# A change to a kernel

A Trainium2 kernel in raw Bass. Each change is traced through the code before it is run; then its result is given, and at the end why.

## The reference

~~~python
import numpy as np
import jax
import jax.numpy as jnp
def _softmax(x, axis=-1):
    return jax.nn.softmax(x, axis=axis)
def _gelu(x):
    return jax.nn.gelu(x, approximate=True)
def _silu(x):
    return jax.nn.silu(x)
def _sigmoid(x):
    return jax.nn.sigmoid(x)
def _layernorm(x, axis=-1, eps=1e-05):
    m = jnp.mean(x, axis=axis, keepdims=True)
    v = jnp.var(x, axis=axis, keepdims=True)
    return (x - m) / jnp.sqrt(v + eps)
def _scatter_add(tgt, idx, src, axis=0):
    return tgt.at[idx].add(src)
def _segment_sum(src, seg, n):
    return jax.ops.segment_sum(src, seg, n)
kernel_name = 'mk_adj_preln_d1_adj_r2_ef0f2d'
def setup_inputs(seed: int=0):
    np.random.seed(seed)
    _w = jnp.asarray
    def _rec_inputs():
        import jax
        import jax.numpy as jnp
        _gk = jax.random.key(seed)
        x = -0.0005207 + 1.001 * jax.random.normal(jax.random.fold_in(_gk, 1), (8192, 128), jnp.float32)
        _w = (1.0 + jnp.arange(8192, dtype=jnp.float32)) ** (-0.5)
        _w = _w / _w.mean()
        _pij = jnp.clip(0.000244141 * _w[:, None] * _w[None, :], 0.0, 1.0)
        _a = jax.random.uniform(jax.random.fold_in(_gk, 2), (8192, 8192)) < _pij
        _a = jnp.logical_or(_a, jnp.eye(8192, dtype=bool))
        _af = _a.astype(jnp.float32)
        _af = _af * jax.random.uniform(jax.random.fold_in(_gk, 3), (8192, 8192), jnp.float32, 0.05, 1)
        adj = _af
        return (x, adj)
    x, adj = _rec_inputs()
    def _L0_gnn_setup():
        import jax, jax.numpy as jnp
        import numpy as np
        ALPHA = 0.1
        N, F = (8192, 128)
        key = jax.random.key(seed)
        k1, k2, k3 = jax.random.split(key, 3)
        x = jax.random.normal(k1, (N, F), dtype=jnp.float32)
        adj = jax.random.uniform(k2, (N, N), dtype=jnp.float32)
        h = jax.random.normal(k3, (N, F), dtype=jnp.float32)
        return {'x': x, 'adj': adj, 'h': h}
    _L0_gnn_all = _L0_gnn_setup()
    _L0_gnn_in = {k: v for k, v in _L0_gnn_all.items() if k in ('h',)}
    del _L0_gnn_all
    return {'x': x, 'adj': adj, 'L0_gnn_h': _L0_gnn_in['h']}
def reference(x, adj, L0_gnn_h):
    import jax
    import jax.numpy as jnp
    def _L0_gnn_ref(x, adj, h):
        import jax, jax.numpy as jnp
        import numpy as np
        ALPHA = 0.1
        N, F = (8192, 128)
        return (1.0 - ALPHA) * (adj @ x) + ALPHA * h
    h = jnp.maximum(_layernorm(x, axis=-1), 0.0)
    x = x + _L0_gnn_ref(h, adj, L0_gnn_h)
    return x
_drawn_inputs = setup_inputs
def setup_inputs(seed=0):
    import zlib
    import numpy as np
    out = dict(_drawn_inputs(seed))
    spreads = {}
    factors = {}
    for name, (base, spread) in spreads.items():
        noise = np.random.default_rng([zlib.crc32(name.encode()), seed]).standard_normal(out[name].shape)
        drawn = base * np.exp(spread * noise) if base else spread * noise
        out[name] = jnp.asarray(drawn.astype(out[name].dtype))
    for name, factor in factors.items():
        out[name] = (out[name] * factor).astype(out[name].dtype)
    return out
~~~

## The kernel

This version passes the check below.

~~~python
from contextlib import ExitStack
import concourse.bass as bass
from concourse import mybir
F32 = mybir.dt.float32
F32R = mybir.dt.float32r
ALU = mybir.AluOpType
ACT = mybir.ActivationFunctionType
ALPHA = 0.1
EPS = 1e-05
P = 128
BM = 512
TILES_U = 4
SPLIT = (3, 2)
TILES_G = TILES_U * len(SPLIT)
SPLIT_G = sum(SPLIT)
LAST_SPLIT = 1
FIRST = 10
LAST = 15
RING = 8
EARLY = 4
SLOTS = 2
HALF = 4096.0
BELOW = 1.0 - 2.0 ** -13
def gnn_layer(nc, adj_t, x_t, h_t, out_t):
    GROUPS, F = x_t.shape[0], x_t.shape[1]
    BLOCKS, UNITS = adj_t.shape[0], adj_t.shape[1]
    KT = GROUPS * TILES_G
    BT = BM // P
    LAPS = UNITS // RING
    assert F == P and UNITS * TILES_U == KT and BLOCKS * BT == KT and UNITS % RING == 0 and UNITS % len(SPLIT) == 0
    PARTS = [SPLIT[u % len(SPLIT)] for u in range(UNITS)]
    PART0 = [sum(PARTS[:u]) for u in range(UNITS)]
    NSPLIT = PARTS[:-1] + [LAST_SPLIT]
    assert FIRST % SLOTS == 0
    def split_units(i, u):
        return i * UNITS + (u - FIRST)
    with ExitStack() as ctx:
        def sb(name, shape, dt=F32):
            return ctx.enter_context(nc.sbuf_tensor(name, shape, dt))
        def sem(name):
            return ctx.enter_context(nc.semaphore(name))
        x_sb = sb("x_sb", [P, KT, P])
        plain_h = sb("plain_h", [P, KT - sum(PARTS), F])
        h1_sb = sb("h1_sb", [P, sum(PARTS), F], F32R)
        h2_sb = sb("h2_sb", [P, sum(PARTS), F], F32R)
        e_sb = sb("e_sb", [P, sum(PARTS), F], F32R)
        adj_sb = sb("adj_sb", [P, RING, TILES_U, BM])
        early_h = sb("early_h", [P, EARLY * SPLIT_G, F])
        a1_sb = sb("a1_sb", [P, SLOTS, max(SPLIT), BM], F32R)
        a2_sb = sb("a2_sb", [P, SLOTS, max(SPLIT), BM], F32R)
        d_sb = sb("d_sb", [P, SLOTS, max(SPLIT), BM], F32R)
        base_sb = sb("base_sb", [P, BM])
        identity = sb("identity", [P, P])
        small_sb = sb("small_sb", [P, BM])
        out_sb = sb("out_sb", [P, BM])
        stats = sb("stats", [P, TILES_G, 6])
        mean2 = sb("mean2", [P, TILES_G])
        shift = sb("shift", [P, TILES_G])
        gap = sb("gap", [P, TILES_G])
        gap2 = sb("gap2", [P, TILES_G])
        spread = sb("spread", [P, TILES_G])
        within = sb("within", [P, TILES_G])
        var = sb("var", [P, TILES_G])
        std = sb("std", [P, TILES_G])
        rough = sb("rough", [P, TILES_G])
        square = sb("square", [P, TILES_G])
        error = sb("error", [P, TILES_G])
        rstd = sb("rstd", [P, TILES_G])
        large = ctx.enter_context(nc.psum_tensor("large", [P, BM], F32))
        small = ctx.enter_context(nc.psum_tensor("small", [P, BM], F32))
        rows = ctx.enter_context(nc.psum_tensor("rows", [P, 2 * TILES_G, F], F32))
        x_loaded = [sem(f"x_loaded{g}") for g in range(GROUPS)]
        end_loaded = sem("end_loaded")
        adj_loaded = [sem(f"adj_loaded{j}") for j in range(RING)]
        rows_ready = sem("rows_ready")
        cleared = sem("cleared")
        identity_ready = sem("identity_ready")
        base_loaded = sem("base_loaded")
        unit_used = sem("unit_used")
        ln_step = sem("ln_step")
        var_ready = sem("var_ready")
        std_ready = sem("std_ready")
        rstd_ready = sem("rstd_ready")
        scale_ready = sem("scale_ready")
        h_ready = sem("h_ready")
        h1_ready = sem("h1_ready")
        e_ready = sem("e_ready")
        h_split = sem("h_split")
        a1_ready = sem("a1_ready")
        a2_ready = sem("a2_ready")
        d_ready = sem("d_ready")
        a1_free = sem("a1_free")
        small_ready = sem("small_ready")
        small_copied = sem("small_copied")
        large_copied = sem("large_copied")
        base_summed = sem("base_summed")
        partly_summed = sem("partly_summed")
        out_ready = sem("out_ready")
        stored = sem("stored")
        block = ctx.enter_context(nc.Block())
        @block.sync
        def _(sp):
            def load_x(g):
                sp.dma_start(x_sb[:, g * TILES_G:(g + 1) * TILES_G, :], x_t[g]).then_inc(x_loaded[g], 16)
            def load_unit(i, u):
                sp.dma_start(adj_sb[:, u % RING, :, :], adj_t[i, u]).then_inc(adj_loaded[u % RING], 16)
            def load_base(i):
                sp.dma_start(base_sb[:, :], h_t[i]).then_inc(base_loaded, 16)
            x_ahead = {0: [1], 1: [2, 3], 2: [4], 3: [5], 4: [6], 5: [7]}
            load_x(0)
            for u in range(UNITS):
                if u >= RING:
                    sp.wait_ge(unit_used, u - RING + 1)
                load_unit(0, u)
                for g in x_ahead.get(u, []):
                    load_x(g)
            load_base(0)
            def load_block_unit(i, u):
                sp.wait_ge(unit_used, i * UNITS + (u - RING + 1))
                load_unit(i, u)
                if u == RING + 4:
                    sp.wait_ge(out_ready, i)
                    load_base(i)
            with sp.Fori(1, BLOCKS - 1) as i:
                for u in range(UNITS):
                    load_block_unit(i, u)
            for u in range(UNITS - 1):
                load_block_unit(BLOCKS - 1, u)
            sp.wait_ge(unit_used, BLOCKS * UNITS - RING)
            half = TILES_U // 2
            for at, loaded in ((0, adj_loaded[(UNITS - 1) % RING]), (half, end_loaded)):
                sp.dma_start(adj_sb[:, (UNITS - 1) % RING, at:at + half, :],
                             adj_t[BLOCKS - 1, UNITS - 1, :, at:at + half, :]).then_inc(loaded, 16)
        @block.gpsimd
        def _(pool):
            nc.gpsimd.memset(identity[:, :], 0.0).then_inc(cleared, 1)
            pool.wait_ge(cleared, 1)
            nc.gpsimd.affine_select(out=identity[:, :], in_=identity[:, :], compare_op=ALU.not_equal, fill=1.0,
                                    base=0, pattern=[[-1, P]], channel_multiplier=1).then_inc(identity_ready, 1)
            for g in range(GROUPS):
                pool.wait_ge(e_ready, g + 1)
                part = e_sb[:, g * SPLIT_G:(g + 1) * SPLIT_G, :]
                nc.gpsimd.tensor_scalar(part, part.bitcast(F32), HALF, 1.0, ALU.mult, ALU.mult).then_inc(h_split, 1)
        @block.tensor
        def _(pe):
            def turn(g):
                pe.wait_ge(x_loaded[g], 16)
                if g >= 2:
                    pe.wait_ge(h_ready, g - 1)
                for k in range(TILES_G):
                    mm = nc.tensor.transpose(rows[:, g % 2 * TILES_G + k, :], x_sb[:, g * TILES_G + k, :],
                                             identity[:, :])
                mm.then_inc(rows_ready, 1)
            def stationary(u, k):
                if k >= PARTS[u]:
                    return plain_h[:, u * TILES_U - PART0[u] + k - PARTS[u], :]
                return early_h[:, PART0[u] % (EARLY * SPLIT_G) + k, :]
            def split_products(i, u, first, last):
                s, n, count = u % SLOTS, NSPLIT[u], split_units(i, u) + 1
                if first and not isinstance(i, int):
                    pe.wait_ge(small_copied, i)
                pe.wait_ge(a1_ready, count)
                for k in range(n):
                    nc.tensor.matmul(small[:, :], h1_sb[:, PART0[u] + k, :], a1_sb[:, s, k, :],
                                     start=(first and k == 0), stop=False)
                pe.wait_ge(a2_ready, count)
                for k in range(n):
                    mm = nc.tensor.matmul(small[:, :], h2_sb[:, PART0[u] + k, :], a2_sb[:, s, k, :],
                                          start=False, stop=(last and k == n - 1))
                if last:
                    mm.then_inc(small_ready, 1)
                if first and not isinstance(i, int):
                    pe.wait_ge(large_copied, i)
                pe.wait_ge(d_ready, count)
                for k in range(n):
                    mm = nc.tensor.matmul(large[:, :], e_sb[:, PART0[u] + k, :], d_sb[:, s, k, :],
                                          start=(u == 0 and k == 0), stop=False)
                    if k == 0:
                        mm.then_inc(a1_free, 1)
                return mm
            def plain_products(i, u, k0, k1=TILES_U):
                for k in range(k0, k1):
                    mm = nc.tensor.matmul(large[:, :], stationary(u, k), adj_sb[:, u % RING, k, :],
                                          start=(u == 0 and k == 0), stop=(u == UNITS - 1 and k == TILES_U - 1))
                return mm
            def mixed_unit(i, u, first, last):
                loaded = (adj_loaded[u % RING], i * (16 * LAPS) + 16 * (u // RING + 1))
                if first or last:
                    split_products(i, u, first, last)
                    pe.wait_ge(*loaded)
                    mm = plain_products(i, u, NSPLIT[u])
                else:
                    pe.wait_ge(*loaded)
                    plain_products(i, u, NSPLIT[u])
                    mm = split_products(i, u, first, last)
                mm.then_inc(unit_used, 1)
            pe.wait_ge(identity_ready, 1)
            turn(0)
            turn(1)
            for u in range(UNITS):
                if 2 <= u + 1 < GROUPS:
                    turn(u + 1)
                if u % len(SPLIT) == 0:
                    pe.wait_ge(h_ready, u // len(SPLIT) + 1)
                if u < FIRST:
                    pe.wait_ge(adj_loaded[u % RING], 16 * (u // RING + 1))
                    plain_products(0, u, 0).then_inc(unit_used, 1)
                else:
                    if u % len(SPLIT) == 0:
                        pe.wait_ge(h_split, u // len(SPLIT) + 1)
                    mixed_unit(0, u, u == FIRST, u == UNITS - 1)
            with pe.Fori(1, BLOCKS - 1) as i:
                for u in range(UNITS):
                    mixed_unit(i, u, u == 0, u == UNITS - 1)
            pe.wait_ge(small_copied, BLOCKS - 1)
            pe.wait_ge(large_copied, BLOCKS - 1)
            for u in range(LAST):
                mixed_unit(BLOCKS - 1, u, u == 0, u == LAST - 1)
            for u in range(LAST, UNITS):
                pe.wait_ge(adj_loaded[u % RING], (BLOCKS - 1) * (16 * LAPS) + 16 * (u // RING + 1))
                if u < UNITS - 1:
                    plain_products(BLOCKS - 1, u, 0).then_inc(unit_used, 1)
            plain_products(BLOCKS - 1, UNITS - 1, 0, TILES_U // 2)
            pe.wait_ge(end_loaded, 16)
            plain_products(BLOCKS - 1, UNITS - 1, TILES_U // 2).then_inc(unit_used, 1)
        @block.scalar
        def _(act):
            def deviation(g):
                act.wait_ge(var_ready, g + 1)
                nc.scalar.activation(std[:, :], var[:, :], ACT.Sqrt).then_inc(std_ready, 1)
            def normalise(g):
                act.wait_ge(scale_ready, g + 1)
                for k in range(TILES_G):
                    j, t = k // TILES_U, k % TILES_U
                    if t < SPLIT[j]:
                        tile = early_h[:, bass.ds(g % EARLY * SPLIT_G + sum(SPLIT[:j]) + t, 1), :]
                    else:
                        at = j * TILES_U - sum(SPLIT[:j + 1]) + t
                        tile = plain_h[:, bass.ds(g * (TILES_G - SPLIT_G) + at, 1), :]
                    last = nc.scalar.activation(tile, rows[:, bass.ds(g % 2 * TILES_G + k, 1), :], ACT.Relu,
                                                scale=rstd[:, k:k + 1], bias=shift[:, k:k + 1])
                last.then_inc(h_ready, 1)
            def leading_h(g):
                act.wait_ge(h_ready, g + 1)
                nc.scalar.activation(h1_sb[:, bass.ds(g * SPLIT_G, SPLIT_G), :],
                                     early_h[:, bass.ds(g % EARLY * SPLIT_G, SPLIT_G), :], ACT.Copy,
                                     scale=BELOW / HALF).then_inc(h1_ready, 1)
            deviation(0)
            normalise(0)
            with act.Fori(1, EARLY) as g:
                deviation(g)
                leading_h(g - 1)
                normalise(g)
            with act.Fori(EARLY, GROUPS) as g:
                deviation(g)
                leading_h(g - 1)
                act.wait_ge(unit_used, (g - EARLY + 1) * len(SPLIT))
                normalise(g)
            leading_h(GROUPS - 1)
            def copy_small(i):
                act.wait_ge(small_ready, i)
                nc.scalar.activation(small_sb[:, :], small[:, :], ACT.Copy,
                                     scale=(1.0 - ALPHA) * (HALF + 1.0)).then_inc(small_copied, 1)
            def copy_large(i):
                act.wait_ge(unit_used, i * UNITS)
                nc.scalar.activation(out_sb[:, :], large[:, :], ACT.Copy,
                                     scale=1.0 - ALPHA).then_inc(large_copied, 1)
            def store(i):
                act.wait_ge(out_ready, i)
                act.dma_start(out_t[i - 1], out_sb[:, :]).then_inc(stored, 16)
            def leading_part(i, u):
                s, n = u % SLOTS, NSPLIT[u]
                act.wait_ge(adj_loaded[u % RING], i * (16 * LAPS) + 16 * (u // RING + 1))
                act.wait_ge(a1_free, split_units(i, u) + 1)
                nc.scalar.activation(a1_sb[:, s, 0:n, :], adj_sb[:, u % RING, 0:n, :],
                                     ACT.Copy, scale=BELOW).then_inc(a1_ready, 1)
            def rest(i, u):
                if u == 0:
                    copy_small(i)
                if u == 1:
                    copy_large(i)
                if u == 8:
                    store(i)
                if u == UNITS - 1:
                    act.wait_ge(stored, i * 16)
            for u in range(FIRST, UNITS):
                leading_part(0, u)
            with act.Fori(1, BLOCKS - 1) as i:
                for u in range(UNITS):
                    leading_part(i, u)
                    rest(i, u)
            for u in range(UNITS):
                if u < LAST:
                    leading_part(BLOCKS - 1, u)
                rest(BLOCKS - 1, u)
            copy_small(BLOCKS)
            store(BLOCKS)
            act.wait_ge(stored, 16 * BLOCKS)
        @block.vector
        def _(dve):
            dve.sem_inc(a1_free, SLOTS)
            def normalisation(g):
                STEPS = 6
                dve.wait_ge(rows_ready, g + 1)
                for k in range(TILES_G):
                    last = nc.vector.bn_stats(stats[:, k, :], rows[:, bass.ds(g % 2 * TILES_G + k, 1), :])
                last.then_inc(ln_step, 1)
                dve.wait_ge(ln_step, g * STEPS + 1)
                nc.vector.tensor_tensor(gap[:, :], stats[:, :, 1], stats[:, :, 4], ALU.subtract)
                nc.vector.tensor_tensor(spread[:, :], stats[:, :, 2], stats[:, :, 5], ALU.add)
                nc.vector.tensor_tensor(mean2[:, :], stats[:, :, 1], stats[:, :, 4],
                                        ALU.add).then_inc(ln_step, 1)
                dve.wait_ge(ln_step, g * STEPS + 2)
                nc.vector.tensor_scalar(within[:, :], spread[:, :], 1.0 / F, EPS, ALU.mult, ALU.add)
                nc.vector.scalar_tensor_tensor(gap2[:, :], gap[:, :], 0.25, gap[:, :],
                                               ALU.mult, ALU.mult).then_inc(ln_step, 1)
                dve.wait_ge(ln_step, g * STEPS + 3)
                nc.vector.tensor_tensor(var[:, :], within[:, :], gap2[:, :], ALU.add).then_inc(var_ready, 1)
                dve.wait_ge(std_ready, g + 1)
                nc.vector.reciprocal(rough[:, :], std[:, :]).then_inc(ln_step, 1)
                dve.wait_ge(ln_step, g * STEPS + 4)
                nc.vector.tensor_tensor(square[:, :], rough[:, :], rough[:, :], ALU.mult).then_inc(ln_step, 1)
                dve.wait_ge(ln_step, g * STEPS + 5)
                nc.vector.scalar_tensor_tensor(error[:, :], square[:, :], -0.5, var[:, :],
                                               ALU.mult, ALU.mult).then_inc(ln_step, 1)
                dve.wait_ge(ln_step, g * STEPS + 6)
                if not isinstance(g, int):
                    dve.wait_ge(h_ready, g)
                nc.vector.scalar_tensor_tensor(rstd[:, :], error[:, :], 1.5, rough[:, :],
                                               ALU.add, ALU.mult).then_inc(rstd_ready, 1)
                dve.wait_ge(rstd_ready, g + 1)
                nc.vector.scalar_tensor_tensor(shift[:, :], mean2[:, :], -0.5, rstd[:, :],
                                               ALU.mult, ALU.mult).then_inc(scale_ready, 1)
            def trailing_h(g):
                dve.wait_ge(h1_ready, g + 1)
                part = bass.ds(g * SPLIT_G, SPLIT_G)
                h1 = h1_sb[:, part, :].bitcast(F32)
                h = early_h[:, bass.ds(g % EARLY * SPLIT_G, SPLIT_G), :]
                nc.vector.scalar_tensor_tensor(h2_sb[:, part, :], h1, -HALF, h, ALU.mult, ALU.add)
                nc.vector.scalar_tensor_tensor(e_sb[:, part, :], h1, -(HALF + 1.0), h,
                                               ALU.mult, ALU.add).then_inc(e_ready, 1)
            normalisation(0)
            with dve.Fori(1, GROUPS) as g:
                normalisation(g)
                trailing_h(g - 1)
            trailing_h(GROUPS - 1)
            def base(i):
                dve.wait_ge(base_loaded, i * 16 + 16)
                nc.vector.scalar_tensor_tensor(base_sb[:, :], base_sb[:, :], ALPHA, x_sb[:, bass.ds(i * BT, BT), :],
                                               ALU.mult, ALU.add).then_inc(base_summed, 1)
            def finish(i, at_end=False):
                dve.wait_ge(base_summed, i)
                dve.wait_ge(small_copied, i)
                nc.vector.tensor_tensor(base_sb[:, :], base_sb[:, :], small_sb[:, :],
                                        ALU.add).then_inc(partly_summed, 1)
                dve.wait_ge(partly_summed, i)
                if at_end:
                    dve.wait_ge(unit_used, BLOCKS * UNITS)
                    nc.vector.scalar_tensor_tensor(out_sb[:, :], large[:, :], 1.0 - ALPHA, base_sb[:, :],
                                                   ALU.mult, ALU.add).then_inc(out_ready, 1)
                    return
                dve.wait_ge(large_copied, i)
                nc.vector.tensor_tensor(out_sb[:, :], out_sb[:, :], base_sb[:, :],
                                        ALU.add).then_inc(out_ready, 1)
            def trailing_parts(i, u):
                s, n, count = u % SLOTS, NSPLIT[u], split_units(i, u) + 1
                a = adj_sb[:, u % RING, 0:n, :]
                a1 = a1_sb[:, s, 0:n, :].bitcast(F32)
                dve.wait_ge(a1_ready, count)
                if not (isinstance(i, int) and i == 0 and u < FIRST + SLOTS):
                    dve.wait_ge(unit_used, i * UNITS + (u - SLOTS + 1))
                nc.vector.tensor_tensor(a2_sb[:, s, 0:n, :], a, a1, ALU.subtract).then_inc(a2_ready, 1)
                nc.vector.scalar_tensor_tensor(d_sb[:, s, 0:n, :], a1, 1.0 + 1.0 / HALF, a,
                                               ALU.mult, ALU.subtract).then_inc(d_ready, 1)
            for u in range(FIRST, UNITS):
                trailing_parts(0, u)
            base(0)
            with dve.Fori(1, BLOCKS - 1) as i:
                for u in range(UNITS):
                    trailing_parts(i, u)
                    if u == 2:
                        finish(i)
                    if u == 12:
                        base(i)
            for u in range(LAST):
                trailing_parts(BLOCKS - 1, u)
                if u == 2:
                    finish(BLOCKS - 1)
                if u == 12:
                    base(BLOCKS - 1)
            finish(BLOCKS, at_end=True)
def kernel(x, adj, L0_gnn_h):
    import numpy as np
    import concourse.bacc as bacc
    from concourse.bass_utils import run_bass_kernel_spmd
    x, adj, h = (np.asarray(a) for a in (x, adj, L0_gnn_h))
    N, F = x.shape
    blocks, units = N // BM, N // (P * TILES_U)
    def transposed(a, rows):
        return np.ascontiguousarray(a.reshape(-1, rows, F).transpose(0, 2, 1))
    arrays = {
        "adj_t": np.ascontiguousarray(adj.reshape(blocks, BM, units, TILES_U, P).transpose(0, 2, 4, 3, 1)),
        "x_t": transposed(x, TILES_G * P),
        "h_t": transposed(h, BM),
    }
    nc = bacc.Bacc("TRN2", target_bir_lowering=False, num_devices=1,
                   dynamic_dma_scratch_size=1024)
    args = [nc.dram_tensor(name, a.shape, F32, kind="ExternalInput").ap() for name, a in arrays.items()]
    out = nc.dram_tensor("out_t", (blocks, F, BM), F32, kind="ExternalOutput").ap()
    gnn_layer(nc, *args, out)
    r = run_bass_kernel_spmd(nc, [arrays], core_ids=[0])
    return np.ascontiguousarray(r.results[0]["out_t"].transpose(0, 2, 1).reshape(N, F))
~~~

## The check

Each version is built for the chip and then run in the instruction-level simulator with its race detector on. The run must end, and the outputs must be finite and agree with the reference within bounds. A version can fail by a data race, a semaphore race, a deadlock, NaN or inf, wrong values, a read of memory that it has not written, or a refusal by the build. The simulator fills memory that was never written with NaN and refuses most reads of bytes that still belong to an earlier tile.

## Change 1, to the kernel above

~~~diff
--- before.py
+++ after.py
@@ -13,7 +13,7 @@
 SPLIT = (3, 2)
 TILES_G = TILES_U * len(SPLIT)
 SPLIT_G = sum(SPLIT)
-LAST_SPLIT = 1
+FEWER = {10:2,14:2}
 FIRST = 10
 LAST = 15
 RING = 8
@@ -30,7 +30,7 @@
     assert F == P and UNITS * TILES_U == KT and BLOCKS * BT == KT and UNITS % RING == 0 and UNITS % len(SPLIT) == 0
     PARTS = [SPLIT[u % len(SPLIT)] for u in range(UNITS)]
     PART0 = [sum(PARTS[:u]) for u in range(UNITS)]
-    NSPLIT = PARTS[:-1] + [LAST_SPLIT]
+    NSPLIT = [FEWER.get(u, n) for u, n in enumerate(PARTS)]
     assert FIRST % SLOTS == 0
     def split_units(i, u):
         return i * UNITS + (u - FIRST)
@@ -69,6 +69,7 @@
         large = ctx.enter_context(nc.psum_tensor("large", [P, BM], F32))
         small = ctx.enter_context(nc.psum_tensor("small", [P, BM], F32))
         rows = ctx.enter_context(nc.psum_tensor("rows", [P, 2 * TILES_G, F], F32))
+        begin_loaded = sem("begin_loaded")
         x_loaded = [sem(f"x_loaded{g}") for g in range(GROUPS)]
         end_loaded = sem("end_loaded")
         adj_loaded = [sem(f"adj_loaded{j}") for j in range(RING)]
@@ -107,7 +108,9 @@
             def load_base(i):
                 sp.dma_start(base_sb[:, :], h_t[i]).then_inc(base_loaded, 16)
             x_ahead = {0: [1], 1: [2, 3], 2: [4], 3: [5], 4: [6], 5: [7]}
-            load_x(0)
+            half = TILES_G // 2
+            sp.dma_start(x_sb[:, 0:half, :], x_t[0, :, 0:half * P]).then_inc(begin_loaded, 16)
+            sp.dma_start(x_sb[:, half:TILES_G, :], x_t[0, :, half * P:TILES_G * P]).then_inc(x_loaded[0], 16)
             for u in range(UNITS):
                 if u >= RING:
                     sp.wait_ge(unit_used, u - RING + 1)
@@ -144,13 +147,16 @@
         @block.tensor
         def _(pe):
             def turn(g):
-                pe.wait_ge(x_loaded[g], 16)
+                pe.wait_ge(begin_loaded if g == 0 else x_loaded[g], 16)
                 if g >= 2:
-                    pe.wait_ge(h_ready, g - 1)
+                    pe.wait_ge(h_ready, (g - 1) * TILES_G)
                 for k in range(TILES_G):
+                    if g == 0 and k == TILES_G // 2:
+                        pe.wait_ge(x_loaded[0], 16)
                     mm = nc.tensor.transpose(rows[:, g % 2 * TILES_G + k, :], x_sb[:, g * TILES_G + k, :],
                                              identity[:, :])
-                mm.then_inc(rows_ready, 1)
+                    if k % BT == BT - 1:
+                        mm.then_inc(rows_ready, 1)
             def stationary(u, k):
                 if k >= PARTS[u]:
                     return plain_h[:, u * TILES_U - PART0[u] + k - PARTS[u], :]
@@ -200,11 +206,12 @@
             for u in range(UNITS):
                 if 2 <= u + 1 < GROUPS:
                     turn(u + 1)
-                if u % len(SPLIT) == 0:
-                    pe.wait_ge(h_ready, u // len(SPLIT) + 1)
                 if u < FIRST:
                     pe.wait_ge(adj_loaded[u % RING], 16 * (u // RING + 1))
-                    plain_products(0, u, 0).then_inc(unit_used, 1)
+                    for k in range(TILES_U):
+                        pe.wait_ge(h_ready, u * TILES_U + k + 1)
+                        mm = plain_products(0, u, k, k + 1)
+                    mm.then_inc(unit_used, 1)
                 else:
                     if u % len(SPLIT) == 0:
                         pe.wait_ge(h_split, u // len(SPLIT) + 1)
@@ -237,11 +244,10 @@
                     else:
                         at = j * TILES_U - sum(SPLIT[:j + 1]) + t
                         tile = plain_h[:, bass.ds(g * (TILES_G - SPLIT_G) + at, 1), :]
-                    last = nc.scalar.activation(tile, rows[:, bass.ds(g % 2 * TILES_G + k, 1), :], ACT.Relu,
-                                                scale=rstd[:, k:k + 1], bias=shift[:, k:k + 1])
-                last.then_inc(h_ready, 1)
+                    nc.scalar.activation(tile, rows[:, bass.ds(g % 2 * TILES_G + k, 1), :], ACT.Relu,
+                                         scale=rstd[:, k:k + 1], bias=shift[:, k:k + 1]).then_inc(h_ready, 1)
             def leading_h(g):
-                act.wait_ge(h_ready, g + 1)
+                act.wait_ge(h_ready, g * TILES_G + TILES_G)
                 nc.scalar.activation(h1_sb[:, bass.ds(g * SPLIT_G, SPLIT_G), :],
                                      early_h[:, bass.ds(g % EARLY * SPLIT_G, SPLIT_G), :], ACT.Copy,
                                      scale=BELOW / HALF).then_inc(h1_ready, 1)
@@ -301,8 +307,9 @@
             dve.sem_inc(a1_free, SLOTS)
             def normalisation(g):
                 STEPS = 6
-                dve.wait_ge(rows_ready, g + 1)
                 for k in range(TILES_G):
+                    if k % BT == 0:
+                        dve.wait_ge(rows_ready, g * (TILES_G // BT) + (k // BT + 1))
                     last = nc.vector.bn_stats(stats[:, k, :], rows[:, bass.ds(g % 2 * TILES_G + k, 1), :])
                 last.then_inc(ln_step, 1)
                 dve.wait_ge(ln_step, g * STEPS + 1)
@@ -325,7 +332,7 @@
                                                ALU.mult, ALU.mult).then_inc(ln_step, 1)
                 dve.wait_ge(ln_step, g * STEPS + 6)
                 if not isinstance(g, int):
-                    dve.wait_ge(h_ready, g)
+                    dve.wait_ge(h_ready, g * TILES_G)
                 nc.vector.scalar_tensor_tensor(rstd[:, :], error[:, :], 1.5, rough[:, :],
                                                ALU.add, ALU.mult).then_inc(rstd_ready, 1)
                 dve.wait_ge(rstd_ready, g + 1)
~~~

### Trace

1. Hunks in order.
- `FEWER = {10:2,14:2}` replaces `LAST_SPLIT`, which changes `NSPLIT` for units 10, 14 and 15.
- New semaphore `begin_loaded`; the load of x group 0 becomes two DMAs into `x_sb`.
- `turn`: new waits; `rows_ready` rises every `BT` transposes into PSUM `rows`.
- PE block-0 loop: the per-group `h_ready` wait goes; per-tile waits are added for `u < FIRST`.
- `normalise`: `h_ready` rises per tile; `leading_h` is rescaled.
- DVE `normalisation`: `rows_ready` is waited per half group; the `h_ready` wait is rescaled.

2. Sizes. KT = 64, TILES_G = 8, GROUPS = 8, UNITS = 16, BLOCKS = 16, BT = 4, LAPS = 2, SPLIT_G = 5. PARTS = 3,2,3,2,…; PART0[u] = 5·(u//2) + 3·(u%2). NSPLIT was PARTS with [15] = 1. It is now [10] = 2, [14] = 2, [15] = 2. No buffer changes size.

3. The new x DMAs. `x_t` is [8,128,1024]. The source `x_t[0,:,0:512]` fills `x_sb[:,0:4,:]`, 512 floats per partition on both sides. The second half is `x_t[0,:,512:1024]` into tiles 4..7. Each DMA has its own semaphore, incremented by 16. `turn(0)` waits `begin_loaded` ≥ 16 before k = 0 and `x_loaded[0]` ≥ 16 at k = 4, so each tile is covered by the DMA that writes it. The later `half = TILES_U // 2` reassigns the name before its own use.

4. PSUM banks of `rows`. It is [128,16,128] fp32: 512 bytes a tile, 8 KiB in all, four banks when it starts on a bank boundary after the two 2 KiB tensors. Tiles 0–3, 4–7, 8–11 and 12–15 then each fill one bank. `rows_ready` fires on the transposes k = 3 and k = 7. DVE waits 2g+1 at k = 0 and 2g+2 at k = 4: 1 and 2 for g = 0, 15 and 16 for g = 7, against a total of 16. Can DVE read a bank that PE still writes? With 2g+1 reached, DVE reads the first bank of the half while PE writes the second. The Trainium skill, "PSUM — Partial Sum Buffer", says matmuls complete in program order and different banks do not collide, so the increment on k = 3 covers k = 0..2. ACT reads `rows` only after `scale_ready` ≥ g+1, which follows all eight `bn_stats`.

5. Rescaled `h_ready` waits; each group adds 8.
- `turn(g)`, g ≥ 2, waits (g−1)·8, meaning group g−2 is fully normalised. That group used the same half of `rows`. For g = 2 the value is 8, for g = 7 it is 48.
- `leading_h(g)` waits 8g+8, all of group g, before reading `early_h`.
- DVE waits 8g before overwriting `rstd` and `shift`, so group g−1 has finished reading them.
All increments come from ACT's in-order queue, one per activation, so each value names one instruction.

6. Per-tile waits for u < 10. The global tile u·4+k is tile (u%2)·4+k of group u//2, so its increment brings the count to 4u+k+1, the value waited. For u = 0, k = 0 that is 1; for u = 9, k = 3 it is 40. `plain_products(0,u,k,k+1)` keeps `start` at u = 0, k = 0 only. `unit_used` sits on the last matmul. PE reads tile k of `early_h`/`plain_h` while ACT writes tile k+1, which is a different byte range.

7. The removed wait for u ≥ 10. It is replaced in effect by `pe.wait_ge(h_split, u//2+1)` at even u. The chain is `h_split` g+1 ← `e_ready` g+1 ← `h1_ready` g+1 ← `h_ready` 8g+8. So `plain_h` and `early_h` of groups 5, 6 and 7 are complete before units 10, 12 and 14.

8. Deadlock? `turn(u+1)` at unit u waits for group u−1 to be normalised. `normalise(g)`, g ≥ 4, waits `unit_used` ≥ 2(g−3). `turn(7)` at u = 6 needs `normalise(5)`, which needs `unit_used` ≥ 4; six units are done. `turn(6)` at u = 5 needs group 4, which needs 2. `normalise(7)` needs 8, and units 0..7, with `turn(7)` ahead of unit 6, need only groups ≤ 5. `h_split` 6 at u = 10 needs `trailing_h(5)` after `normalisation(6)` and `leading_h(5)` after `deviation(6)`, both reachable. No cycle forms.

9. `stationary` under the new NSPLIT. For u = 14, plain products run k = 2, 3. k = 2 < PARTS = 3 reads `early_h` index 35 % 20 + 2 = 17. Group 7 writes slots 7%4·5 = 15..19, and tile j = 0, t = 2 goes to 17. Group 7 is the last writer there, so the data stays for every block. For u = 10, k = 2 reads 25 % 20 + 2 = 7. Group 5 writes slots 5..9 with t = 2 at 7, and no group 9 exists to overwrite it. Group 1's earlier use of slot 7 ends before `normalise(5)`, which waits `unit_used` ≥ 4. For u = 15, n = 2 = PARTS: k = 0, 1 are split with `h1_sb` 38, 39 (< 40), and k = 2, 3 read `plain_h` 60−38+0 = 22 and 23 (< 24). In the last block unit 15 runs plain from k = 0 on `early_h` 18, 19, which are group 7's j = 1 tiles. Every k of every unit is covered once, either by 0..n−1 or by n..3.

10. Slots and counts with changed n. `a1_sb`, `a2_sb` and `d_sb` hold 3 tiles per slot and n ≤ 3. ACT, DVE and PE all use `NSPLIT[u]`, so PE reads only the tiles just written. `a1_ready`, `a2_ready`, `d_ready` and `a1_free` rise once per unit regardless of n. `a1_free` fires on the first `d` matmul, after the `a1` matmuls and after `d_ready`, so both readers of `a1_sb` are done. `small_ready` sits on the last `a2` matmul, k = n−1.

11. Accumulation flags. Block 0's `small` starts at u = 10, k = 0. At u = 15 the `large` stop flag falls on plain k = 3, still the last matmul since `last` runs the split first. The transposes touch only `rows` banks.

12. Numerics. Units 10 and 14 each move one tile from the split path to plain fp32, and unit 15 moves one the other way. The split count per full block falls from 39 to 38 tiles, so the error is not expected to grow.

13. Weighing. No fault was found. The riskiest new access is DVE's `bn_stats` on `rows` while PE transposes the second half of the group. It is closed by `if k % BT == BT - 1: mm.then_inc(rows_ready, 1)` together with four tiles per bank, given a bank-aligned `rows`. Next are the `early_h` reads at slots 7 and 17, closed by groups 5 and 7 being the last writers and by the `h_split` wait. A smaller risk is the builder's handling of the 3-D destination against the 2-D sliced source, whose element counts match. The forecast is a pass.

Verdict before the run: it passes the check (chance of passing: 88 in 100).

### Result

The version passed the check.

## Why change 1 passed

A near version failed with a data race:

~~~text
PsumBankConflict: PSUM bank conflict (core 0): DVE READ(rows) and the earlier PE WRITE(rows) both use PSUM bank 2, partitions 0-31, and nothing orders them: the earlier instruction is PE instruction #4 and engine DVE is only synchronized with PE instructions through #1.
Prior Instruction I-292 :  PE Matmult out=[dt.float32@rows_set+384:[[2048, 128], [1, 128]]] in=[dt.float32@identity_set:[[128, 128], [1, 128]], dt.float32@x_sb_set+384:[[8192, 128], [1, 128]]] start_tensor_calc=True stop_tensor_calc=True is_transpose=True tile_size=(128, 128) tile_position=(0, 0)  update:S[rows_ready]++1
[cut]
~~~

From that version to this one:

~~~diff
--- before.py
+++ after.py
@@ -154,6 +154,8 @@
                     if g == 0 and k == TILES_G // 2:
                         pe.wait_ge(x_loaded[0], 16)
-                    nc.tensor.transpose(rows[:, g % 2 * TILES_G + k, :], x_sb[:, g * TILES_G + k, :],
-                                        identity[:, :]).then_inc(rows_ready, 1)
+                    mm = nc.tensor.transpose(rows[:, g % 2 * TILES_G + k, :], x_sb[:, g * TILES_G + k, :],
+                                             identity[:, :])
+                    if k % BT == BT - 1:
+                        mm.then_inc(rows_ready, 1)
             def stationary(u, k):
                 if k >= PARTS[u]:
@@ -307,5 +309,6 @@
                 STEPS = 6
                 for k in range(TILES_G):
-                    dve.wait_ge(rows_ready, g * TILES_G + (k + 1))
+                    if k % BT == 0:
+                        dve.wait_ge(rows_ready, g * (TILES_G // BT) + (k // BT + 1))
                     last = nc.vector.bn_stats(stats[:, k, :], rows[:, bass.ds(g % 2 * TILES_G + k, 1), :])
                 last.then_inc(ln_step, 1)
~~~

The tightest place is DVE's `bn_stats` on PSUM `rows` while PE still transposes the same group. A tile of `rows` is 128 fp32, 512 bytes, so four tiles fill one 2 KiB bank. The deciding rule comes from the Trainium skill, "PSUM — Partial Sum Buffer": two engines on one bank and quadrant collide even at different addresses, so the guard goes by bank.

The lines `if k % BT == BT - 1: mm.then_inc(rows_ready, 1)` and `if k % BT == 0: dve.wait_ge(rows_ready, ...)` keep that rule because BT = 4. DVE enters a bank only after its fourth transpose has completed, and PE is by then in another bank.

The near version incremented `rows_ready` on every transpose and waited `g * TILES_G + (k + 1)`. The message names the prior write I-292 at `rows_set+384`, which is tile 3 (3·128), PE instruction #4, in bank 2, with DVE synchronized only through #1. The read is likely `bn_stats` of tile 0; its instruction is cut. The tiles differ and the bank is the same, so message and skill page agree.

The original kernel was protected by one increment after all eight transposes. Bank 2 for tile 3 fits `rows` starting after `large` and `small`. The chip was not run.

The trace in hindsight. Step 4 decided it: 512 bytes a tile, four tiles a bank, increments at k = 3 and k = 7, waits 2g+1 and 2g+2. Step 4 assumed that `rows` starts on a bank boundary, a placement that is not printed; the pass under the race detector and the near version's bank 2 for tile 3 support it. Step 13's doubt about the 3-D destination against the 2-D source is settled: the build accepted both DMAs. Step 12 was an expectation; its count of 39 to 38 split tiles holds, and the outputs met the bounds.

To carry over. When a wait between PE's writes to PSUM and another engine's reads is made finer, work out how many tiles share a 2 KiB bank and check that the wait covers the last write into each bank, not only the tile that is read.
